# A change to a kernel

A Trainium2 kernel in raw Bass for eight cores. Each change is traced through the code before it is run; then its result is given, and at the end why.

## The inputs

From the reference program:

~~~python
kernel_name = 'mk_seq_preln_d1_jaxref_1024_7ed302'
def setup_inputs(seed: int = 0):
    np.random.seed(seed)
    _w = jnp.asarray
    def _L0_attn_setup():
        import jax, jax.numpy as jnp
        import numpy as np
        H = 16
        LN_EPS = 1e-05
        def _layernorm(x, g, b):
            mu = jnp.mean(x, axis=-1, keepdims=True)
            var = jnp.mean(jnp.square(x - mu), axis=-1, keepdims=True)
            return (x - mu) * jax.lax.rsqrt(var + LN_EPS) * g + b
        key = jax.random.key(seed)
        ks = jax.random.split(key, 4)
        B, T, D = (32, 1024, 1024)
        s = 1.0 / np.sqrt(D)
        return {'x': jax.random.normal(ks[0], (B, T, D), dtype=jnp.float32), 'ln_g': jnp.ones((D,), jnp.float32), 'ln_b': jnp.zeros((D,), jnp.float32), 'Wq': jax.random.normal(ks[1], (D, D), dtype=jnp.float32) * s, 'bq': jnp.zeros((D,), jnp.float32), 'Wk': jax.random.normal(ks[2], (D, D), dtype=jnp.float32) * s, 'bk': jnp.zeros((D,), jnp.float32), 'Wv': jax.random.normal(ks[3], (D, D), dtype=jnp.float32) * s, 'bv': jnp.zeros((D,), jnp.float32)}
    _L0_attn_in = _L0_attn_setup()
    def _L0_ffn_setup():
        import jax, jax.numpy as jnp
        import numpy as np
        DIM = 1024
        HIDDEN = 3072
        SCALE = 1.0 / 127.0
        def _dequant(w_int, dtype):
            return w_int.astype(dtype) * jnp.asarray(SCALE, dtype)
        key = jax.random.key(seed)
        k_x, k_g, k_u, k_d = jax.random.split(key, 4)
        x = jax.random.normal(k_x, (4, 2048, DIM), dtype=jnp.float32)
        w_gate = jax.random.randint(k_g, (HIDDEN, DIM), -127, 128, dtype=jnp.int32)
        w_up = jax.random.randint(k_u, (HIDDEN, DIM), -127, 128, dtype=jnp.int32)
        w_down = jax.random.randint(k_d, (DIM, HIDDEN), -127, 128, dtype=jnp.int32)
        return {'x': x, 'w_gate': w_gate, 'w_up': w_up, 'w_down': w_down}
    _L0_ffn_in = _L0_ffn_setup()
    _d = {
        "L0_attn_x": _L0_attn_in["x"],
        "L0_attn_ln_g": _L0_attn_in["ln_g"],
        "L0_attn_ln_b": _L0_attn_in["ln_b"],
        "L0_attn_Wq": _L0_attn_in["Wq"],
        "L0_attn_bq": _L0_attn_in["bq"],
        "L0_attn_Wk": _L0_attn_in["Wk"],
        "L0_attn_bk": _L0_attn_in["bk"],
        "L0_attn_Wv": _L0_attn_in["Wv"],
        "L0_attn_bv": _L0_attn_in["bv"],
        "L0_ffn_w_gate": _L0_ffn_in["w_gate"],
        "L0_ffn_w_up": _L0_ffn_in["w_up"],
        "L0_ffn_w_down": _L0_ffn_in["w_down"],
    }
    _x0 = _d["L0_attn_x"]
    _d["L0_attn_x"] = jax.random.normal(jax.random.fold_in(jax.random.key(seed), 1), (16, 2048, 1024), dtype=_x0.dtype)
    del _x0
    return _d
~~~

## The kernel

This version passes the check below. Parts that the changes do not touch are left out, as marked.

~~~python
import numpy as np
import concourse.bass as bass
import concourse.mybir as mybir
from concourse.bass_utils import run_bass_kernel_spmd
F32 = mybir.dt.float32
BF16 = mybir.dt.bfloat16
I32 = mybir.dt.int32
AF = mybir.ActivationFunctionType
AX = mybir.AxisListType
OP = mybir.AluOpType
NCORES = 8
T = 2048
D = 1024
HID = 3072
NSEQ = 2
TOK = NSEQ * T
NCH = TOK // 128
CPS = T // 128
# ... lines 19 to 27 stand in the diff
    def __init__(self, nc):
        self.nc = nc
        self.queue = {e: [] for e in self.ENGINES}
        self.count = {}
        self.handle = {}
        for name in self.SIGNAL.values():
            self._sem(name)
# ... lines 35 to 43 left out
    def op(self, eng, fn, *after, signal=True):
        if not signal:
            self.queue[eng].append((_flat(after), fn, None, 0))
            return None
        h, tok = self._bump(self.SIGNAL[eng], 1)
        self.queue[eng].append((_flat(after), fn, h, 1))
        return tok
    def dma(self, eng, sem, out, in_, *after):
        h, tok = self._bump("d_" + sem, 16)
        self.queue[eng].append((_flat(after), lambda e: e.dma_start(out=out, in_=in_), h, 16))
        return tok
# ... lines 55 to 72 left out
def _flat(tokens):
    out = []
    for t in tokens:
        if t is None:
# ... lines 77 to 79 left out
        else:
            out.append(t)
    return out
class Slots:
    def __init__(self, n):
        self.n = n
        self.free = [[] for _ in range(n)]
def build():
    nc = bass.Bass("TRN2", target_bir_lowering=False)
    def din(name, shape, dt=F32):
        return nc.dram_tensor(name, shape, dt, kind="ExternalInput").ap()
    def scratch(name, shape, dt):
        return nc.dram_tensor(name, shape, dt, kind="Internal").ap()
    x_in = din("x", [TOK, D])
    g_in = din("ln_g", [128, NDT])
    b_in = din("ln_b", [128, NDT])
    w_in = {w: din("W" + w, [NDT, 128, D]) for w in "qkv"}
# ... lines 97 to 110 stand in the diff
    s_m = scratch("s_m", [NSEQ, D], F32)
    arena = nc.alloc_sbuf_tensor("arena", [128, 207 * KB], mybir.dt.uint8)
    base = nc.lookup_mloc(arena).addr
    def A(name, shape, dt, kb):
        return nc.alloc_sbuf_tensor_at(name, shape, dt, offset=base + int(kb * KB)).ap()
    ident = A("ident_f", [128, 128], F32, 0)
    ones = A("ones", [128, 128], F32, 0.5)
    identb = A("ident_b", [128, 128], BF16, 1)
    st = A("st", [128, NCH, 12], F32, 1.25)
    st3 = A("st3", [128, NCH, 6], F32, 2.75)
# ... lines 121 to 126 left out
    bst = A("bst", [128, 2, 12], F32, 4)
    rq = A("rq", [128, 2, 16], F32, 4.25)
    mrow = A("mrow", [NDT, NSEQ, 128], F32, 4.5)
    att = A("att", [128, NSEQ, NDT, 130], F32, 8)
# ... lines 131 to 145 stand in the diff
    xt = A("xt", [128, 8, 2, NDT, 128], BF16, 128.5)
    x1 = A("x1", [128, 2, D], F32, 160.5)
    wkst = A("wkst", [128, NDT, D], F32, 84.5)
    t1 = A("t1", [128, D], F32, 168.5)
    hl1 = A("hl1", [128, 2, D], BF16, 172.5)
    bk_bc = A("bk_bc", [128, D], F32, 176.5)
    bv_bc = A("bv_bc", [128, D], F32, 180.5)
# ... lines 153 to 174 stand in the diff
    pfree = [[] for _ in range(8)]
    turn = [0]
    def next_bank():
        i = turn[0] % 4
        turn[0] += 1
        return i
    def mm(out, lhsT, rhs, start, stop, *after, signal=False):
        return P.op("tensor", lambda e: e.matmul(out, lhsT, rhs, start=start, stop=stop,
                                                 skip_group_check=True), *after, signal=signal)
    def group(pairs, *after, bank=None):
        i = next_bank() if bank is None else bank
        tok = None
        for n, (lhsT, rhs) in enumerate(pairs):
            last = n == len(pairs) - 1
            tok = mm(pb[i], lhsT, rhs, n == 0, last, *((list(after) + pfree[i]) if n == 0 else ()),
                     signal=last)
        return i, tok
    def dve(fn, *after):
        return P.op("vector", fn, *after)
    def act(fn, *after):
        return P.op("scalar", fn, *after)
    def pool(fn, *after):
        return P.op("gpsimd", fn, *after)
    xs = Slots(4)
    xtok = {}
    def load_x(c, i):
        xtok[c] = P.dma("sync", f"x{i}", xbuf(i), x_in[c * 128:(c + 1) * 128, :], xs.free[i])
    load_x(0, 0)
    c_id = P.dma("gpsimd", "c0", ident, ident_in[:, :])
# ... lines 204 to 208 left out
    def moments(src, dst, i, *after):
        a = dve(lambda e: e.bn_stats(out=bst[:, i, 0:6], in_=src[:, 0:512]), *after, bfree[i])
        b = dve(lambda e: e.bn_stats(out=bst[:, i, 6:12], in_=src[:, 512:1024]))
        g = dve(lambda e: e.bn_aggr(out=dst[:, 0:2],
                                    in_=bst[:, i, :].rearrange("p (g x) -> p g x", x=6)), a, b)
        bfree[i] = [g]
        return g
# ... lines 216 to 229 left out
    tfree = [[], []]
    hlfree = [[], []]
    def normal(src, scale, shift, j, *after):
        t, hl = tbuf[j], hlbuf[j]
        a = act(lambda e: e.activation(out=t, in_=src, func=AF.Identity, bias=shift, scale=scale),
                *after, tfree[j])
        b = dve(lambda e: e.tensor_copy(out=hl[:, 0], in_=t), a, hlfree[j])
        d = dve(lambda e: e.tensor_sub(out=hl[:, 1], in0=t, in1=hl[:, 0]), b)
        tfree[j] = [d]
        return a, d
    def turned(j, ready, dst, *after):
        hl = hlbuf[j]
        out = []
        for v in range(2):
            for k in range(NDT):
                tok = P.op("tensor", lambda e, v=v, k=k: e.transpose(
                    pbb[v][:, k * 128:(k + 1) * 128], hl[:, v, k * 128:(k + 1) * 128], identb),
                    *((ready, c_idb, pfree[6 + v]) if k == 0 else ()), signal=k == NDT - 1)
            flat = dst[:, v].rearrange("p a b -> p (a b)")
            if v == 0:
                m = act(lambda e, flat=flat, v=v: e.copy(flat, pbb[v]), tok, *after)
            else:
                m = dve(lambda e, flat=flat, v=v: e.tensor_copy(out=flat, in_=pbb[v]), tok, *after)
            pfree[6 + v] = [m]
            out.append(m)
        hlfree[j] = [tok]
        return out
# ... lines 257 to 260 left out
    def weight_pair(w, slot, k, buf, ld):
        hi = act(lambda e: e.activation(out=wsl[slot][:, 0, k, :], in_=buf, func=AF.Copy,
                                        scale=g_col[:, k:k + 1]), ld, c_g, wfree[slot])
        lo = dve(lambda e: e.scalar_tensor_tensor(out=wsl[slot][:, 1, k, :], in0=buf,
# ... lines 265 to 276 left out
    def weight_tile(w, slot, k):
        i = nst[0] % 2
        nst[0] += 1
        buf = stage[:, i, :]
# ... lines 281 to 283 left out
        stg.free[i] = [wtok[w][-1]]
    wsum = {}
    wtok = {w: [] for w in "qkv"}
    def bias_row(w, dst, src, banks=(None, None)):
        nonlocal accfree
        ld = P.dma("sync", "brow" + w, dst, src.partition_broadcast(128))
        out = []
        for h in range(2):
            hs = slice(h * 512, (h + 1) * 512)
            i, tok = group([(ones, acc[:, hs])], c_ones, wsum[w], bank=banks[h])
            m = dve(lambda e, i=i, hs=hs: e.tensor_add(out=dst[:, hs], in0=dst[:, hs], in1=pb[i]),
                    tok, ld)
            pfree[i] = [m]
            out.append(m)
        accfree = [tok]
        return out
    def bias_col(w):
        nonlocal accfree
        ld = P.dma("sync", "bqc", bq_in_col, bq_in[:, :])
        i = next_bank()
        for k in range(NDT):
            tok = mm(pb[i][:, k:k + 1], acc[:, k * 128:(k + 1) * 128], ones[:, 0:1], True, True,
                     *((wsum[w], pfree[i]) if k == 0 else ()), signal=k == NDT - 1)
        m = dve(lambda e: e.tensor_add(out=bq_col, in0=bq_in_col, in1=pb[i][:, 0:NDT]), tok, ld)
        pfree[i] = [m]
        accfree = [tok]
        return m
    def project(w, slot, tile, h, *after, bank=None):
        hs = slice(h * 512, (h + 1) * 512)
        pairs = []
        for k in range(NDT):
# ... lines 315 to 327 stand in the diff
    xstore = {}
    xready = {}
    kfree = [[], []]
    kstore = {}
# ... lines 332 to 335 left out
    def prep_a(c):
        sready[c] = stats(c, c % 4)
    def prep_b(c):
        s = st[:, c, :]
        a, nready[c] = normal(xbuf(c % 4), s[:, 7:8], s[:, 9:10], c % 2, sready[c][0])
        xs.free[c % 4] = [a]
    def prep_c(c):
        i = c % 8
        xready[c] = turned(c % 2, nready[c], xt[:, i], xts.free[i])
        xstore[c] = P.dma("gpsimd", f"xst{i}", s_xT[c],
                          xt[:, i].rearrange("p v a b -> p (v a b)"), xready[c])
    def max_done(s):
        out = []
        for h in range(2):
            i = next_bank()
            for j in range(4):
                k = 4 * h + j
                tok = P.op("tensor", lambda e, i=i, j=j, k=k: e.transpose(
                    pb[i][:, j * 128:(j + 1) * 128], kmax[:, s, k * 128:(k + 1) * 128], ident),
                    *((kmtok[s], c_id, pfree[i]) if j == 0 else ()), signal=j == 3)
            m = dve(lambda e, i=i, h=h: e.tensor_reduce(
                out=mcol[:, s, 4 * h:4 * h + 4], in_=pb[i].rearrange("p (a b) -> p a b", b=128),
                axis=AX.X, op=OP.max), tok)
# ... lines 359 to 364 left out
        pfree[i] = [m]
# ... lines 366 to 378 left out
    first = [next_bank(), next_bank()]
    for k in range(NDT):
# ... lines 381 to 385 left out
        for h in range(2):
            for n, (a, b) in enumerate(((0, 0), (0, 1), (1, 0))):
                tok = mm(pb[first[h]], xt[:, 0, a, k, :], wsl[0][:, b, k, h * 512:(h + 1) * 512],
                         k == 0 and n == 0, k == NDT - 1 and n == 2,
                         *((wtok["k"][k], xready[0]) if n == 0 else ()),
                         signal=k == NDT - 1 and n == 2)
# ... lines 392 to 408 left out
    klast = None
    for c in range(NCH):
# ... lines 411 to 416 left out
        ev = []
        for h in range(2):
            hs = slice(h * 512, (h + 1) * 512)
            pi, tok = early[c][h] if c in early else project("k", 0, xt[:, i], h, xready[c])
# ... lines 421 to 426 left out
        xts.free[i] = [tok, xstore[c]]
        klast = tok
# ... lines 429 to 444 left out
    kls = Slots(3)
    for i in range(3):
        kls.free[i] = []
    klk = {}
# ... lines 449 to 452 left out
    ekready = {}
    vready = {}
    attready = {}
    def load_k(c):
        i = c % 3
        klk[c] = P.dma("sync", f"kl{i}", kl[:, i, :], s_k[c * 128:(c + 1) * 128, :], kstore[c], kls.free[i])
# ... lines 459 to 468 left out
        kls.free[i] = [b]
# ... lines 470 to 473 left out
        ekready[c] = (b, estok)
    def attend(c):
        s, j = c // CPS, c % 2
        b0 = 4 + 2 * s
        for p in range(NDT):
            tok = mm(pb[b0 + p // 4][:, (p % 4) * 128:(p % 4 + 1) * 128],
# ... lines 480 to 482 left out
                     signal=p == NDT - 1)
# ... lines 484 to 488 left out
    def sums_done(s):
        nonlocal esfree
        i = next_bank()
        for p in range(NDT):
            tok = mm(pb[i][:, p:p + 1], esum[:, p * 128:(p + 1) * 128], ones[:, 0:1], True, True,
                     *((estok, c_ones, pfree[i]) if p == 0 else ()), signal=p == NDT - 1)
        esfree = [tok]
        r = dve(lambda e: e.reciprocal(out=rk[:, s, :], in_=pb[i][:, 0:NDT]), tok)
        pfree[i] = [r]
        rkready[s] = r
    def attend_done(s, last):
# ... lines 500 to 502 left out
        for n in range(2):
            for q in range(2):
                ps = slice(64 * q, 64 * q + 64)
                m = dve(lambda e, n=n, q=q, ps=ps: e.tensor_tensor(
                    out=att[ps, s, 4 * n:4 * n + 4, 64 * q:64 * q + 64],
                    in0=pb[b0 + n][ps, :].rearrange("p (a b) -> p a b", b=128)[:, :, 64 * q:64 * q + 64],
                    in1=rk[ps, s, 4 * n:4 * n + 4].unsqueeze(2).to_broadcast([64, 4, 64]),
                    op=OP.mult), r, last, c_att)
                out.append(m)
            pfree[b0 + n] = [out[-2], out[-1]]
        attready[s] = out
    for c in range(4):
        load_xt(32 + c, c)
# ... lines 516 to 521 stand in the diff
        if c + 4 < NCH:
            load_xt(32 + c + 4, c + 4)
        if c + 2 < NCH:
            load_k(c + 2)
        ev = []
        for h in range(2):
            hs = slice(h * 512, (h + 1) * 512)
            pi, tok = project("v", 1, xt[:, i], h, xready[c])
            m = dve(lambda e, pi=pi, hs=hs, c=c: e.tensor_add(
                out=vs[:, c % 2, hs], in0=pb[pi], in1=bv_bc[:, hs]), tok, c_bv, vfree[c % 2])
            pfree[pi] = [m]
            ev.append(m)
            if h == 0 and c > 0:
                attend(c - 1)
            if h == 0 and (c + 1) % CPS == 0:
                sums_done(c // CPS)
            if h == 0 and c + 1 < NCH:
                exps(c + 1)
        vready[c] = ev
        xts.free[i] = [tok]
        if 1 <= c <= NDT:
# ... lines 543 to 590 stand in the diff
        src = pb[b][:, 0:130 * m_].rearrange("p (a b) -> p a b", b=130)
        a = dve(lambda e: e.reciprocal(out=r.rearrange("p (a b) -> p a b", b=2), in_=src[:, :, 128:130]), tok)
        m = dve(lambda e: e.tensor_tensor(
            out=yt[:, 384 * n:384 * n + 128 * m_].rearrange("p (a l) -> p a l", l=64),
            in0=src[:, :, 0:128].rearrange("p a (h l) -> p a h l", l=64),
            in1=r.rearrange("p (a b) -> p a b", b=2).unsqueeze(3).to_broadcast([128, m_, 2, 64]),
            op=OP.mult), a, ytfree)
        pfree[b] = [m]
# ... lines 599 to 651 stand in the diff
            pairs = []
            for d in range(NDT):
                for a, v in ((0, 0), (0, 1), (1, 0)):
                    pairs.append((wsl[0][:, a, d, es], xt[:, s0:s0 + 4, v, d, :]))
            pi, tok = group(pairs, wtok["q"][-1], [xready[4 * b + j] for j in range(4)])
            i = nq % 3
            nq += 1
            m = act(lambda e, pi=pi, i=i, k=k: e.activation(out=qs[:, i, :], in_=pb[pi], func=AF.Exp,
                                                            bias=bq_col[:, k:k + 1]), tok, c_bq, qfree[i])
# ... lines 661 to 758 stand in the diff
    return nc
_NC_CACHE = {}
def kernel(**inputs):
    def arr(name, dt=np.float32):
        return np.asarray(inputs[name], dtype=dt)
    x = np.ascontiguousarray(arr("L0_attn_x"))
    B = x.shape[0]
    per = B // NCORES
    if "main" not in _NC_CACHE:
        _NC_CACHE["main"] = build()
    nc = _NC_CACHE["main"]
    def cols(v):
# ... lines 771 to 779 stand in the diff
        "Wq": wt("L0_attn_Wq"),
        "Wk": wt("L0_attn_Wk"),
        "Wv": wt("L0_attn_Wv"),
# ... lines 783 to 790 stand in the diff
    for c in range(NCORES):
        m = dict(common)
        m["x"] = np.ascontiguousarray(x[c * per:(c + 1) * per].reshape(per * x.shape[1], x.shape[2]))
        in_maps.append(m)
    res = run_bass_kernel_spmd(nc, in_maps, core_ids=list(range(NCORES)))
    out = np.concatenate([np.asarray(r["out"]) for r in res.results], axis=0)
    return out.reshape(B, x.shape[1], x.shape[2])
~~~

## The check

Each version is built for the chip and then run in the instruction-level simulator with its race detector on. The run must end, and the outputs must be finite and agree with the reference within bounds. A version can fail by a data race, a semaphore race, a deadlock, NaN or inf, wrong values, a read of memory that it has not written, or a refusal by the build. The simulator fills memory that was never written with NaN and refuses most reads of bytes that still belong to an earlier tile. The race detector takes semaphore waits and drains, with what follows from them, as order. Queue order serves between TensorE's matmuls and transposes, except in the row-tile case below; on another engine it does not order a compute instruction's write after an earlier compute instruction's read, whatever the distance. It also counts as data races, when nothing orders them, two engines on one PSUM bank and 32-partition quadrant, reads included; two matmuls from different row tiles of one tiling mode into one bank and quadrant; and two Pool instructions in which different Q7 cores both read or both write the same 16 partitions, the cores being counted from each operand's start partition. A wait on an engine's compute instruction covers its earlier compute instructions. Most reads of SBUF or PSUM bytes last written under another tensor's name are refused, padding included.

## Change 1, to the kernel above

~~~diff
--- before.py
+++ after.py
@@ -19,9 +19,22 @@
 NDT = D // 128
 NHC = HID // 128
 NBLK = TOK // 512
+NPAIR = NHC // 2
+NSB = TOK // 1024
 EPS = 1e-5
 QS = 1.0 / 127.0
 KB = 1024
+SEQ = (3, 2, 1, 5, 4, 7, 6)
+BANK = {3: "P", 2: "Q", 1: "R", 5: "P", 4: "Q", 7: "R", 6: "T"}
+ASUM = {1: (11, 22, OP.add), 2: (21, 22, OP.add), 5: (11, 12, OP.add),
+        6: (21, 11, OP.subtract), 7: (12, 22, OP.subtract)}
+BSUM = {1: (11, 22, OP.add), 3: (12, 22, OP.subtract), 4: (21, 11, OP.subtract),
+        6: (11, 12, OP.add), 7: (21, 22, OP.add)}
+APLAIN = {3: 11, 4: 22}
+BPLAIN = {2: 11, 5: 22}
+APLACE = {1: 0, 2: 1, 5: 2, 6: 3, 7: 4, 3: 5, 4: 6}
+BPLACE = {1: 0, 3: 1, 4: 2, 6: 3, 7: 4, 2: 5, 5: 6}
+WBLOCK = {11: 5, 22: 6, 12: 7, 21: 8}
 class Prog:
     ENGINES = ("sync", "gpsimd", "vector", "scalar", "tensor")
     SIGNAL = {"tensor": "te", "vector": "dv", "scalar": "ac", "gpsimd": "po"}
@@ -97,14 +110,15 @@
     bq_in = din("bq", [128, NDT])
     bk_in = din("bk", [D])
     bv_in = din("bv", [D])
-    wgu_in = din("wgu", [NHC, 128, 2 * D], I32)
-    wd_in = din("wd", [128, NHC * D], I32)
+    wgu_in = din("wgu", [NPAIR, 2, 128, 4 * 512], I32)
+    wd_in = din("wd", [NPAIR, 128, 4 * 512], I32)
     ident_in = din("ident", [128, 128])
     out_hbm = nc.dram_tensor("out", [TOK, D], F32, kind="ExternalOutput").ap()
-    s_wgu = scratch("s_wgu", [NHC, 128, 2 * D], BF16)
-    s_wd = scratch("s_wd", [128, NHC * D], BF16)
+    s_wgu = scratch("s_wgu", [NPAIR, 2, 128, 7 * 512], BF16)
+    s_wd = scratch("s_wd", [7, 128, NPAIR, 512], BF16)
     s_xT = scratch("s_xT", [NCH, 128, 2 * D], BF16)
-    s_hT = scratch("s_hT", [NCH, 128, 2 * D], BF16)
+    s_n = scratch("s_n", [NSB, 7, 4, 128, D], BF16)
+    s_g = scratch("s_g", [NCH // 2, 7, 128, NPAIR, 256], BF16)
     s_k = scratch("s_k", [TOK, D], F32)
     s_qT = scratch("s_qT", [NDT, 128, TOK], F32)
     s_h = scratch("s_h", [TOK, D], F32)
@@ -131,15 +145,19 @@
     x0 = A("x0", [128, 2, D], F32, 16.5)
     t0 = A("t0", [128, D], F32, 24.5)
     hl0 = A("hl0", [128, 2, D], BF16, 28.5)
-    ht = A("ht", [128, 2, NDT, 128], BF16, 32.5)
-    qc = A("qc", [128, 2, NDT, 128], F32, 36.5)
-    rb = A("rb", [128, D], F32, 44.5)
-    yt = A("yt", [128, D], F32, 48.5)
     kst = A("kst", [128, 2, D], F32, 32.5)
     kmax = A("kmax", [128, NSEQ, D], F32, 40.5)
     ek = A("ek", [128, 2, D], F32, 32.5)
     vs = A("vs", [128, 2, D], F32, 40.5)
     esum = A("esum", [128, D], F32, 48.5)
+    qc = A("qc", [128, 2, NDT, 128], F32, 24.5)
+    rb = A("rb", [128, D], F32, 32.5)
+    yt = A("yt", [128, D], F32, 36.5)
+    ty = A("ty", [128, D], F32, 40.5)
+    nb = A("nb", [128, 4, 512], F32, 44.5)
+    nsum = A("nsum", [128, 2, 512], F32, 116.5)
+    npr = A("npr", [128, 2, 2, 512], BF16, 120.5)
+    wb = [A(f"wb{i}", [128, 9, 512], BF16, kb) for i, kb in enumerate((160.5, 169.5, 16.5))]
     wsl = [A(f"w{i}", [128, 2, NDT, D], BF16, 52.5 + 32 * i) for i in range(2)]
     stage = A("stage", [128, 2, D], F32, 116.5)
     acc = A("acc", [128, D], F32, 124.5)
@@ -153,22 +171,21 @@
     m_bc = A("m_bc", [128, NSEQ, D], F32, 184.5)
     kl = A("kl", [128, 3, D], F32, 192.5)
     qs = A("qs", [128, 3, 512], F32, 192.5)
-    wd_a = A("wd_a", [128, 16, D], BF16, 52.5)
-    ring = A("ring", [128, 6, 2, NDT, 128], BF16, 84.5)
-    ost = A("ost", [128, 2, 512], F32, 108.5)
-    h1 = A("h1", [128, 2, D], F32, 112.5)
-    h_b = A("h_b", [128, 4, 2, 512], BF16, 120.5)
-    h_a = A("h_a", [128, 16, 2, 512], BF16, 128.5)
-    hx = A("hx", [128, 4, 2, NDT, 128], BF16, 160.5)
-    wd_b = A("wd_b", [128, 8, D], BF16, 176.5)
-    h_c = A("h_c", [128, 4, 2, 512], BF16, 192.5)
-    gt = A("gt", [128, 3, 512], F32, 200.5)
+    nx = [A(f"nx{i}", [128, 4, 2, 4, 128], BF16, 160.5 + 8 * i if i < 4 else 84.5 + 8 * (i - 4))
+          for i in range(7)]
+    ring = [A(f"ring{i}", [128, 7, 4, 128], BF16, kb) for i, kb in enumerate((108.5, 198.5, 52.5, 59.5))]
+    hf = A("hf", [128, 9, 512], F32, 66.5)
+    ho = A("ho", [128, 7, 4, 2, 128], BF16, 128.5)
+    ps = A("ps", [128, 2, 3, 512], F32, 142.5)
+    gt = [A(f"gt{i}", [128, 512], F32, kb) for i, kb in enumerate((124.5, 126.5, 154.5, 156.5))]
+    wdn = [A(f"wdn{i}", [128, NPAIR, 512], BF16, kb)
+           for i, kb in enumerate((16.5, 28.5, 40.5, 160.5, 172.5, 84.5, 96.5))]
+    hring = [A(f"hr{i}", [128, NPAIR, 2, 128], BF16, kb)
+             for i, kb in enumerate((108.5, 198.5, 116.5, 52.5, 58.5, 64.5, 70.5))]
+    h1 = [A(f"h1{i}", [128, 2, D], F32, kb) for i, kb in enumerate((184.5, 76.5))]
+    ost = A("ost", [128, 4, 512], F32, 128.5)
     def xbuf(i):
         return x0[:, i, :] if i < 2 else x1[:, i - 2, :]
-    def hid(hc):
-        return h_a[:, hc] if hc < 16 else (h_b[:, hc - 16] if hc < 20 else h_c[:, hc - 20])
-    def wdown(hc):
-        return wd_a[:, hc] if hc < 16 else wd_b[:, hc - 16]
     pb = [nc.alloc_psum_tensor(f"pb{i}", [128, 512], F32).ap() for i in range(8)]
     pbb = [pb[6 + v].bitcast(BF16) for v in range(2)]
     P = Prog(nc)
@@ -315,13 +332,33 @@
             for a, b in ((0, 0), (0, 1), (1, 0)):
                 pairs.append((tile[:, a, k, :], wsl[slot][:, b, k, hs]))
         return group(pairs, wtok[w][-1], *after, bank=bank)
-    cast = []
-    def cast_piece(n):
-        if n < NHC:
-            cast.append(P.dma("gpsimd", "cast", s_wgu[n], wgu_in[n]))
-        elif n < NHC + 12:
-            s = slice((n - NHC) * 2 * D, (n - NHC + 1) * 2 * D)
-            cast.append(P.dma("gpsimd", "cast", s_wd[:, s], wd_in[:, s]))
+    wbs = Slots(3)
+    wbl = {}
+    wbsum = {}
+    wgu_st = {}
+    wd_st = {}
+    NPIECE = 3 * NPAIR
+    def piece_load(n):
+        i = n % 3
+        src = wgu_in[n // 2, n % 2] if n < 2 * NPAIR else wd_in[n - 2 * NPAIR]
+        wbl[n] = P.dma("gpsimd", f"wb{i}", wb[i][:, 5:9, :].rearrange("p a b -> p (a b)"), src, wbs.free[i])
+    def piece_sum(n):
+        buf = wb[n % 3]
+        sums, place = (ASUM, APLACE) if n < 2 * NPAIR else (BSUM, BPLACE)
+        wbsum[n] = [dve(lambda e, m=m, a=a, b=b, op=op: e.tensor_tensor(
+            out=buf[:, place[m], :], in0=buf[:, WBLOCK[a], :], in1=buf[:, WBLOCK[b], :], op=op),
+            wbl[n], wbs.free[n % 3]) for m, (a, b, op) in sums.items()]
+    def piece_store(n):
+        i = n % 3
+        if n < 2 * NPAIR:
+            t = P.dma("sync", f"wbs{i}", s_wgu[n // 2, n % 2], wb[i][:, 0:7, :].rearrange("p a b -> p (a b)"),
+                      wbsum[n])
+            wgu_st[n] = t
+        else:
+            t = P.dma("sync", f"wbs{i}", s_wd[:, :, n - 2 * NPAIR, :].transpose([1, 0, 2]), wb[i][:, 0:7, :],
+                      wbsum[n])
+            wd_st[n - 2 * NPAIR] = t
+        wbs.free[i] = [t]
     sready = {}
     nready = {}
     xts = Slots(8)
@@ -516,6 +553,10 @@
     for c in range(2):
         load_k(c)
     exps(0)
+    kend = [klast, kfree[0], kfree[1], tfree, hlfree, ev, xs.free]
+    for i in range(3):
+        wbs.free[i] = kend
+    piece_load(0)
     c_bq = None
     for c in range(NCH):
         i = c % 8
@@ -543,48 +584,56 @@
             weight_tile("q", 0, c - 1)
         if c == NDT + 1:
             c_bq = bias_col("q")
-        if c % 2 == 0:
-            cast_piece(c)
-            cast_piece(c + 1)
+        for n in range(max(c, 2 * c - 28), max(c + 1, 2 * c - 26)):
+            if n + 1 < NPIECE:
+                piece_load(n + 1)
+            piece_sum(n)
+            if n > 0:
+                piece_store(n - 1)
+    piece_store(NPIECE - 1)
     attend(NCH - 1)
     vlast = tok
-    cast_piece(32)
-    cast_piece(33)
-    cast_piece(34)
-    cast_piece(35)
+    klast3 = list(kls.free[0]) + list(kls.free[1]) + list(kls.free[2])
+    vend = [vlast, vready[NCH - 1], klast3]
     qstore = {}
     hstore = {}
-    htstore = {}
     qcs = Slots(2)
     qcl = {}
     rbfree = []
     ytfree = []
-    htfree = []
+    tyfree = []
+    nbfree = []
     rbtok = {}
     yparts = {}
-    hready = {}
-    n3 = {}
-    first_y = [True]
-    def y_load(c):
-        nonlocal rbfree
-        i = c % 2
-        extra = [attready[1], ekready[NCH - 1][1]] if first_y[0] else []
-        first_y[0] = False
-        load_x(c, i)
+    yorder = [8 * b + 4 * h + j for b in range(NSB) for j in range(4) for h in range(2)]
+    ystart = [attready[1], ekready[NCH - 1][1], vend, wbs.free]
+    ysl = {c: n % 2 for n, c in enumerate(yorder)}
+    nstore = {}
+    nbtok = {}
+    nsfree = [[ystart], [ystart]]
+    npfree = [[ystart], [ystart]]
+    nread = []
+    def y_fetch(c):
+        i = ysl[c]
+        extra = ystart if c in yorder[:2] else []
+        xtok[c] = P.dma("sync", f"x{i}", x0[:, i, :], x_in[c * 128:(c + 1) * 128, :], xs.free[i], extra)
         qcl[c] = P.dma("sync", f"qc{i}", qc[:, i], s_qT[:, :, c * 128:(c + 1) * 128].transpose([1, 0, 2]),
                        [qstore[(k, c // 4)] for k in range(NDT)], qcs.free[i], extra)
-        rbtok[c] = act(lambda e: e.activation(out=rb, in_=xbuf(i), func=AF.Identity,
+    def y_base(c):
+        nonlocal rbfree
+        i = ysl[c]
+        rbtok[c] = act(lambda e: e.activation(out=rb, in_=x0[:, i, :], func=AF.Identity,
                                               bias=st[:, c, 8:9], scale=st[:, c, 10:11]),
-                       xtok[c], sready[c], rbfree, extra)
+                       xtok[c], sready[c], rbfree, ystart if c == yorder[0] else [])
         xs.free[i] = [rbtok[c]]
         yparts[c] = []
     def y_part(c, n):
         nonlocal ytfree
-        s, i = c // CPS, c % 2
-        b = 4 + n % 2
-        ps = range(3 * n, min(3 * n + 3, NDT))
-        m_ = len(ps)
-        for j, p in enumerate(ps):
+        s, i = c // CPS, ysl[c]
+        b = 6 + n % 2
+        heads = range(3 * n, min(3 * n + 3, NDT))
+        m_ = len(heads)
+        for j, p in enumerate(heads):
             tok = mm(pb[b][:, j * 130:(j + 1) * 130], qc[:, i, p, :], att[:, s, p, :], j == 0, True,
                      *((qcl[c], attready[s], pfree[b]) if j == 0 else ()), signal=j == m_ - 1)
         r = rq[:, n % 2, 0:2 * m_]
@@ -599,53 +648,128 @@
         yparts[c].append(m)
         if n == 2:
             qcs.free[i] = [tok]
+    ytok = {}
     def y_sum(c):
-        nonlocal ytfree, rbfree
+        nonlocal ytfree
         m = pool(lambda e: e.tensor_add(out=rb, in0=rb, in1=yt), yparts[c], rbtok[c])
         ytfree = [m]
-        hready[c] = m
+        ytok[c] = m
         hstore[c] = P.dma("gpsimd", "hst", s_h[c * 128:(c + 1) * 128, :], rb, m)
+    def y_var(c):
+        s = st3[:, c, :]
+        g = moments(rb, s, ysl[c], ytok[c])
+        ytok[c] = dve(lambda e: e.tensor_scalar_add(out=s[:, 2:3], in0=s[:, 1:2], scalar1=EPS), g)
+    def y_root(c):
+        s = st3[:, c, :]
+        ytok[c] = act(lambda e: e.activation(out=s[:, 3:4], in_=s[:, 2:3], func=AF.Sqrt), ytok[c])
+    def y_scale(c):
+        s = st3[:, c, :]
+        q = dve(lambda e: e.reciprocal(out=s[:, 4:5], in_=s[:, 3:4]), ytok[c])
+        ytok[c] = dve(lambda e: e.tensor_scalar(out=s[:, 5:6], in0=s[:, 4:5], scalar1=s[:, 0:1],
+                                                scalar2=-1.0, op0=OP.mult, op1=OP.mult), q)
     def y_norm(c):
         nonlocal rbfree
         s = st3[:, c, :]
-        g = moments(rb, s, c % 2, hready[c])
-        v = dve(lambda e: e.tensor_scalar_add(out=s[:, 2:3], in0=s[:, 1:2], scalar1=EPS), g)
-        r = act(lambda e: e.activation(out=s[:, 3:4], in_=s[:, 2:3], func=AF.Sqrt), v)
-        q = dve(lambda e: e.reciprocal(out=s[:, 4:5], in_=s[:, 3:4]), r)
-        n = dve(lambda e: e.tensor_scalar(out=s[:, 5:6], in0=s[:, 4:5], scalar1=s[:, 0:1], scalar2=-1.0,
-                                          op0=OP.mult, op1=OP.mult), q)
-        a, n3[c] = normal(rb, s[:, 4:5], s[:, 5:6], 0, n)
+        a = act(lambda e: e.activation(out=ty, in_=rb, func=AF.Identity, bias=s[:, 5:6], scale=s[:, 4:5]),
+                ytok[c], tyfree)
+        ytok[c] = a
         rbfree = [a, hstore[c]]
     def y_turn(c):
-        nonlocal htfree
-        ev = turned(0, n3[c], ht, htfree)
-        htstore[c] = P.dma("gpsimd", "htst", s_hT[c], ht.rearrange("p v a b -> p (v a b)"), ev)
-        htfree = [htstore[c]]
-    def y_steps(c):
-        def four():
-            y_sum(c)
-            y_norm(c)
-        def five():
-            if c + 1 < NCH:
-                y_load(c + 1)
-        return [lambda: y_part(c, 0), lambda: y_part(c, 1), lambda: y_part(c, 2), four, five,
-                lambda: y_turn(c)]
-    qfree = [[klk[NCH - 3 + i]] for i in range(3)]
-    for i in range(3):
-        qfree[i] = list(kls.free[0]) + list(kls.free[1]) + list(kls.free[2])
+        nonlocal tyfree
+        toks = []
+        for h in range(2):
+            for k in range(4):
+                tok = P.op("tensor", lambda e, h=h, k=k: e.transpose(
+                    pb[6 + h][:, k * 128:(k + 1) * 128], ty[:, (4 * h + k) * 128:(4 * h + k + 1) * 128], ident),
+                    *((ytok[c], c_id, pfree[6 + h]) if k == 0 else ()), signal=k == 3)
+            toks.append(tok)
+        tyfree = [tok]
+        ytok[c] = toks
+    def y_blocks(c):
+        half = c % 8 // 4
+        for h in range(2):
+            m = act(lambda e, h=h: e.copy(nb[:, 2 * half + h, :], pb[6 + h]), ytok[c][h], nbfree)
+            pfree[6 + h] = [m]
+            nbtok[(half, h)] = m
+    nblock = {11: 0, 21: 1, 12: 2, 22: 3}
+    def y_product(b, j, n):
+        nonlocal nbfree, nread
+        i = n % 2
+        if n < 7:
+            m = SEQ[n]
+            ready = list(nbtok.values())
+            if m in BSUM:
+                x, y, op = BSUM[m]
+                src = nsum[:, i, :]
+                ready = dve(lambda e: e.tensor_tensor(out=src, in0=nb[:, nblock[x], :],
+                                                      in1=nb[:, nblock[y], :], op=op), ready, nsfree[i])
+            else:
+                src = nb[:, nblock[BPLAIN[m]], :]
+            hi = act(lambda e: e.copy(npr[:, i, 0, :], src), ready, npfree[i])
+            nread.append((src, hi, ready))
+        if n > 0:
+            src, hi, ready = nread.pop(0)
+            k = (n - 1) % 2
+            lo = dve(lambda e: e.tensor_sub(out=npr[:, k, 1, :], in0=src, in1=npr[:, k, 0, :]), hi, ready,
+                     npfree[k])
+            nsfree[k] = [lo, hi]
+            nstore[(b, n - 1, j)] = P.dma("gpsimd", f"npr{k}", s_n[b, n - 1, j],
+                                          npr[:, k].rearrange("p v t -> p (v t)"), lo)
+            npfree[k] = [nstore[(b, n - 1, j)]]
+            nbfree = [lo, hi]
+    def y_steps(b):
+        out = []
+        for n, c in enumerate(yorder[8 * b:8 * b + 8]):
+            g = 8 * b + n
+            nxt = yorder[g + 1] if g + 1 < NCH else None
+            def begin(c=c, nxt=nxt):
+                if nxt is not None:
+                    y_fetch(nxt)
+                y_part(c, 0)
+            def norm(c=c, nxt=nxt):
+                y_norm(c)
+                if nxt is not None:
+                    y_base(nxt)
+            out += [begin, lambda c=c: y_part(c, 1), lambda c=c: y_part(c, 2), lambda c=c: y_sum(c),
+                    lambda c=c: y_var(c), lambda c=c: y_root(c), lambda c=c: y_scale(c), norm,
+                    lambda c=c: y_turn(c), lambda c=c: y_blocks(c)]
+            if n % 2 == 1:
+                out += [lambda j=n // 2, m=m: y_product(b, j, m) for m in range(8)]
+        return out
+    class Steps:
+        def __init__(self, steps, calls):
+            self.steps, self.calls, self.done, self.turn = steps, calls, 0, 0
+        def __call__(self):
+            self.turn += 1
+            upto = min(len(self.steps), len(self.steps) * self.turn // self.calls)
+            while self.done < upto:
+                self.steps[self.done]()
+                self.done += 1
+    rfree = [[vend], [vend], [], []]
+    rld = {}
+    def load_ring(n):
+        i = n % 4
+        k = n % (2 * NPAIR)
+        rld[n] = P.dma("sync", f"ring{i}", ring[i].rearrange("p m a b -> p (m a b)"), s_wgu[k // 2, k % 2],
+                       wgu_st[k], rfree[i])
+    nxfree = [[vend, wbs.free] for _ in range(7)]
+    nxld = {}
+    def load_nx(b, n):
+        nxld[(b, n)] = P.dma("sync", f"nx{n}", nx[n].rearrange("p j v a t -> p j (v a t)"),
+                             s_n[b, n].transpose([1, 0, 2]), [nstore[(b, n, j)] for j in range(4)], nxfree[n])
+    qfree = [[klast3] for _ in range(3)]
     nq = 0
     def load_q_block(b):
         for j in range(4):
             load_xt(64 + 4 * b + j, 4 * b + j)
     load_q_block(0)
     load_q_block(1)
-    steps = []
+    fill = None
     for b in range(NBLK):
-        if b == 4:
-            y_load(0)
-            for c in range(4):
-                f = y_steps(c)
-                steps += [f[0], f[1], f[2], f[3], f[4], None, f[5], None]
+        if b == 2:
+            y_fetch(yorder[0])
+            y_base(yorder[0])
+            fill = Steps(y_steps(0), 44)
         s0 = 4 * (b % 2)
         for k in range(NDT):
             es = slice(k * 128, (k + 1) * 128)
@@ -661,98 +785,210 @@
             pfree[pi] = [m]
             qstore[(k, b)] = P.dma("gpsimd", f"qst{i}", s_qT[k, :, b * 512:(b + 1) * 512], qs[:, i, :], m)
             qfree[i] = [qstore[(k, b)]]
-            if steps:
-                f = steps.pop(0)
-                if f is not None:
-                    f()
+            if fill:
+                fill()
         for j in range(4):
             xts.free[s0 + j] = [tok]
         if b + 2 < NBLK:
             load_q_block(b + 2)
     qlast = tok
-    wlast = cast[-1]
-    rfree = [[vlast] for _ in range(6)]
-    rld = {}
-    def load_ring(n):
-        i = n % 6
-        rld[n] = P.dma("sync", f"ring{i}", ring[:, i].rearrange("p g a b -> p (g a b)"), s_wgu[n % NHC],
-                       wlast, rfree[i])
-    hxfree = []
-    hxld = {}
-    def load_hx(b):
-        hxld[b] = [P.dma("sync", f"hx{j}", hx[:, j].rearrange("p v a b -> p (v a b)"), s_hT[4 * b + j],
-                         htstore[4 * b + j], hxfree) for j in range(4)]
-    for n in range(6):
-        load_ring(n)
-    load_hx(0)
-    steps = [f for c in range(4, NCH) for f in y_steps(c)]
-    wdl = [P.dma("sync", "wda", wd_a.rearrange("p a b -> p (a b)"), s_wd[:, 0:16 * D], wlast, qlast),
-           P.dma("sync", "wdb", wd_b.rearrange("p a b -> p (a b)"), s_wd[:, 16 * D:], wlast)]
+    rfree[2] = [qlast]
+    rfree[3] = [qlast]
+    load_ring(0)
+    load_ring(1)
+    for n in range(7):
+        load_nx(0, n)
+    load_ring(2)
+    load_ring(3)
+    bank6 = [0]
+    psfree = [[qlast, qfree], [qlast, qfree]]
+    nset = [0]
+    def strassen(pairs_of, after_of, use12, use21, use11, use22, step):
+        k = nset[0] % 2
+        nset[0] += 1
+        s3, s2, s1 = ps[:, k, 0, :], ps[:, k, 1, :], ps[:, k, 2, :]
+        free = psfree[k]
+        bank, tok, kept = {}, {}, {}
+        for m in SEQ:
+            r = BANK[m]
+            first = r not in bank
+            if first:
+                bank[r] = bank6[0] % 6
+                bank6[0] += 1
+            i = bank[r]
+            pairs = pairs_of(m)
+            for n, (lhsT, rhs) in enumerate(pairs):
+                last = n == len(pairs) - 1
+                t = mm(pb[i], lhsT, rhs, first and n == 0, last,
+                       *((after_of(m), pfree[i] if first else kept[r]) if n == 0 else ()), signal=last)
+            tok[m] = t
+            if m == 3:
+                kept[r] = act(lambda e, i=i: e.copy(s3, pb[i]), t, free)
+            elif m == 2:
+                kept[r] = act(lambda e, i=i: e.copy(s2, pb[i]), t, free)
+                diff = pool(lambda e: e.tensor_sub(out=s3, in0=s3, in1=s2), kept["P"], kept["Q"])
+            elif m == 1:
+                kept[r] = act(lambda e, i=i: e.copy(s1, pb[i]), t, free)
+                both = pool(lambda e: e.tensor_add(out=s1, in0=s1, in1=s3), kept["R"], diff)
+            elif m == 5:
+                p_read = use12(i, t)
+            elif m == 4:
+                q_read = use21(i, t)
+                a = dve(lambda e, i=i: e.tensor_add(out=s2, in0=pb[i], in1=s3), t, diff)
+                b = dve(lambda e, j=bank["P"]: e.tensor_sub(out=s2, in0=s2, in1=pb[j]), a, tok[5])
+                pfree[bank["P"]] = [p_read, b]
+                pfree[i] = [q_read, a]
+            elif m == 7:
+                c = dve(lambda e, i=i: e.tensor_add(out=s2, in0=pb[i], in1=s2), t, b)
+                pfree[i] = [c]
+                u11 = use11(s2, c)
+            else:
+                c = dve(lambda e, i=i: e.tensor_add(out=s1, in0=pb[i], in1=s1), t, both)
+                pfree[i] = [c]
+                u22 = use22(s1, c)
+            step(m, t)
+        psfree[k] = [u11, u22, a, both]
+    hblock = {11: 0, 12: 1, 21: 2, 22: 3}
+    hffree = [[] for _ in range(9)]
+    hofree = [[] for _ in range(7)]
+    gtfree = [[qfree], [qfree], [qfree], [qfree]]
+    gstore = {}
+    lastmm = [None]
+    wdl = {}
+    hld = {}
+    hrfree = [[] for _ in range(7)]
+    def load_down(n, *after):
+        wdl[n] = P.dma("sync", f"wdn{n}", wdn[n].rearrange("p a b -> p (a b)"),
+                       s_wd[BPLACE[SEQ[n]]].rearrange("p a b -> p (a b)"), list(wd_st.values()), *after)
+    def load_hr(n):
+        j, k = divmod(n, 7)
+        hld[n] = P.dma("sync", f"hr{n % 7}", hring[n % 7].rearrange("p a v t -> p (a v t)"),
+                       s_g[j, k].rearrange("p a b -> p (a b)"),
+                       [gstore[(j // 4, p, k)] for p in range(NPAIR)], hrfree[n % 7])
+    for b in range(NSB):
+        fill = Steps(y_steps(b + 1), 150) if b + 1 < NSB else None
+        if b == NSB - 1:
+            yend = [nsfree, npfree, nbfree, tyfree, ytfree, rbfree, qcs.free, xs.free]
+            for n in range(3):
+                load_down(n, yend)
+            hrfree[2] = yend
+        for p in range(NPAIR):
+            n = (b * NPAIR + p) * 2
+            gtok = {}
+            htok = {}
+            def operands(n):
+                return lambda m: [(ring[n % 4][:, APLACE[m], k, :], nx[SEQ.index(m)][:, :, v, k, :])
+                                  for k in range(4) for v in range(2)]
+            def silu(q, t, src, *after):
+                gtok[q] = act(lambda e: e.activation(out=gt[q], in_=src, func=AF.Silu, scale=QS), t, gtfree[q],
+                              *after)
+                return gtok[q]
+            def gated(q, t, src):
+                htok[q] = dve(lambda e: e.scalar_tensor_tensor(
+                    out=hf[:, q, :], in0=src, scalar=QS, in1=gt[q], op0=OP.mult, op1=OP.mult),
+                    t, gtok[q], hffree[q])
+                gtfree[q] = [htok[q]]
+                return htok[q]
+            def step(m, t):
+                lastmm[0] = t
+                if fill:
+                    fill()
+                if p == NPAIR - 1 and step.u == 1:
+                    nxfree[SEQ.index(m)] = [t]
+                    if b + 1 < NSB:
+                        load_nx(b + 1, SEQ.index(m))
+            for u, use in enumerate((silu, gated)):
+                step.u = u
+                strassen(operands(n + u), lambda m, n=n + u: (rld[n], nxld[(b, SEQ.index(m))]),
+                         lambda i, t: use(2, t, pb[i]), lambda i, t: use(1, t, pb[i]),
+                         lambda src, t: use(0, t, src), lambda src, t: use(3, t, src), step)
+                rfree[(n + u) % 4] = [lastmm[0]]
+                if n + u + 4 < 2 * NPAIR * NSB:
+                    load_ring(n + u + 4)
+            reads = {q: [] for q in range(4)}
+            for k, m in enumerate(SEQ):
+                if m in ASUM:
+                    x, y, op = ASUM[m]
+                    x, y = hblock[x], hblock[y]
+                    q = 4 + list(ASUM).index(m)
+                    src = hf[:, q, :]
+                    ready = pool(lambda e, src=src, x=x, y=y, op=op: e.tensor_tensor(
+                        out=src, in0=hf[:, x, :], in1=hf[:, y, :], op=op), htok[x], htok[y], hffree[q])
+                    reads[x].append(ready)
+                    reads[y].append(ready)
+                else:
+                    q = hblock[APLAIN[m]]
+                    src = hf[:, q, :]
+                    ready = htok[q]
+                src = src.rearrange("p (j t) -> p j t", t=128)
+                hi = act(lambda e, src=src, k=k: e.copy(ho[:, k, :, 0, :], src), ready, hofree[k])
+                lo = dve(lambda e, src=src, k=k: e.tensor_sub(out=ho[:, k, :, 1, :], in0=src,
+                                                              in1=ho[:, k, :, 0, :]), hi, ready, hofree[k])
+                if q >= 4:
+                    hffree[q] = [lo]
+                else:
+                    reads[q].append(lo)
+                gstore[(b, p, k)] = P.dma(
+                    "gpsimd", f"ho{k}", s_g[4 * b:4 * b + 4, k, :, p, :].transpose([1, 0, 2]),
+                    ho[:, k].rearrange("p j v t -> p j (v t)"), lo)
+                hofree[k] = [gstore[(b, p, k)]]
+            for q in range(4):
+                hffree[q] = reads[q]
+    hend = [lastmm[0], hffree, hofree, gtfree, psfree]
+    hrfree[0] = [rfree[0]]
+    hrfree[1] = [rfree[1]]
+    for i in range(3, 7):
+        hrfree[i] = hend
     h1s = Slots(2)
+    h1s.free = [hend, hend]
     h1ld = {}
-    def load_h1(c):
-        i = c % 2
-        h1ld[c] = P.dma("sync", f"h1{i}", h1[:, i, :], s_h[c * 128:(c + 1) * 128, :], hstore[c], h1s.free[i])
-    gfree = [[], [], []]
-    hfree = [qlast, qfree[0], qfree[1], qfree[2]]
-    ofree = [[], []]
+    ofree = [hend, hend, hend, hend]
     outs = []
-    for b in range(NBLK):
-        hready_b = {}
-        for hc in range(NHC):
-            n = b * NHC + hc
-            gi = n % 3
-            banks = []
-            for u in range(2):
-                pairs = []
-                for k in range(NDT):
-                    for v in range(2):
-                        pairs.append((ring[:, n % 6, u, k, :], hx[:, :, v, k, :]))
-                banks.append(group(pairs, rld[n], hxld[b]))
-                if u == 0:
-                    sg = act(lambda e, gi=gi, i=banks[0][0]: e.activation(
-                        out=gt[:, gi, :], in_=pb[i], func=AF.Silu, scale=QS), banks[0][1], gfree[gi])
-                    pfree[banks[0][0]] = [sg]
-            rfree[n % 6] = [banks[1][1]]
-            mu = dve(lambda e, gi=gi, i=banks[1][0]: e.scalar_tensor_tensor(
-                out=gt[:, gi, :], in0=pb[i], scalar=QS, in1=gt[:, gi, :], op0=OP.mult, op1=OP.mult),
-                banks[1][1], sg)
-            pfree[banks[1][0]] = [mu]
-            dst = hid(hc)
-            hi = act(lambda e, gi=gi, dst=dst: e.copy(dst[:, 0], gt[:, gi, :]), mu, hfree)
-            lo = dve(lambda e, gi=gi, dst=dst: e.tensor_sub(out=dst[:, 1], in0=gt[:, gi, :], in1=dst[:, 0]), hi)
-            gfree[gi] = [lo]
-            hready_b[hc] = lo
-            if n + 6 < NBLK * NHC:
-                load_ring(n + 6)
-            if steps:
-                steps.pop(0)()
-        hxfree = [banks[1][1]]
-        if b == 0:
-            load_h1(0)
-            load_h1(1)
-        if b + 1 < NBLK:
-            load_hx(b + 1)
-        for tc in range(4):
-            c = 4 * b + tc
-            for half in range(2):
-                hs = slice(half * 512, (half + 1) * 512)
-                pairs = []
-                for hc in range(NHC):
-                    for v in range(2):
-                        pairs.append((hid(hc)[:, v, tc * 128:(tc + 1) * 128], wdown(hc)[:, hs]))
-                pi, tok = group(pairs, [hready_b[hc] for hc in range(NHC)], wdl)
-                m = dve(lambda e, pi=pi, half=half, c=c, hs=hs: e.scalar_tensor_tensor(
-                    out=ost[:, half, :], in0=pb[pi], scalar=QS, in1=h1[:, c % 2, hs],
-                    op0=OP.mult, op1=OP.add), tok, h1ld[c], ofree[half])
-                pfree[pi] = [m]
-                o = P.dma("gpsimd", f"out{half}", out_hbm[c * 128:(c + 1) * 128, hs], ost[:, half, :], m)
-                ofree[half] = [o]
-                outs.append(o)
-            h1s.free[c % 2] = [m]
-            if c + 2 < NCH:
-                load_h1(c + 2)
-        hfree = [tok]
+    def load_h1(j):
+        i = j % 2
+        for h in range(2):
+            c = 8 * (j // 4) + 4 * h + j % 4
+            h1ld[(j, h)] = P.dma("sync", f"h1{i}{h}", h1[i][:, h, :], s_h[c * 128:(c + 1) * 128, :],
+                                 hstore[c], h1s.free[i])
+    for n in range(3):
+        load_hr(n)
+    load_down(3, hend)
+    load_hr(3)
+    load_down(4, hend)
+    load_hr(4)
+    load_down(5, hend)
+    load_hr(5)
+    load_down(6, hend)
+    load_hr(6)
+    load_h1(0)
+    load_h1(1)
+    for j in range(NCH // 2):
+        last = []
+        def write(q, t, src, j=j):
+            h, w = q // 2, q % 2
+            c = 8 * (j // 4) + 4 * h + j % 4
+            ws = slice(w * 512, (w + 1) * 512)
+            m = dve(lambda e: e.scalar_tensor_tensor(out=ost[:, q, :], in0=src, scalar=QS,
+                                                     in1=h1[j % 2][:, h, ws], op0=OP.mult, op1=OP.add),
+                    t, h1ld[(j, h)], ofree[q])
+            o = P.dma("gpsimd", f"out{q}", out_hbm[c * 128:(c + 1) * 128, ws], ost[:, q, :], m)
+            ofree[q] = [o]
+            outs.append(o)
+            last.append(m)
+            return m
+        def step(m, t, j=j):
+            n = 7 * j + SEQ.index(m)
+            hrfree[n % 7] = [t]
+            if n + 7 < 7 * (NCH // 2):
+                load_hr(n + 7)
+        strassen(lambda m, j=j: [(hring[SEQ.index(m)][:, p, v, :], wdn[SEQ.index(m)][:, p, :])
+                                 for p in range(NPAIR) for v in range(2)],
+                 lambda m, j=j: (hld[7 * j + SEQ.index(m)], wdl[SEQ.index(m)]),
+                 lambda i, t: write(1, t, pb[i]), lambda i, t: write(2, t, pb[i]),
+                 lambda src, t: write(0, t, src), lambda src, t: write(3, t, src), step)
+        h1s.free[j % 2] = last
+        if j + 2 < NCH // 2:
+            load_h1(j + 2)
     P.op("sync", lambda e: e.nop(), outs, signal=False)
     with nc.Block() as block:
         P.emit(block)
@@ -771,9 +1007,12 @@
         return np.ascontiguousarray(v.reshape(NDT, 128).T)
     def wt(name):
         return np.ascontiguousarray(arr(name).T).reshape(NDT, 128, D)
-    gu = np.stack([arr("L0_ffn_w_gate", np.int32), arr("L0_ffn_w_up", np.int32)])
-    gu = gu.reshape(2, NHC, 128, NDT, 128).transpose(1, 4, 0, 3, 2)
-    wd = arr("L0_ffn_w_down", np.int32).reshape(D, NHC, 128).transpose(2, 1, 0)
+    def blocks(w):
+        w = w.reshape(2, NPAIR, 128, 2, 4, 128).transpose(0, 3, 1, 5, 4, 2)
+        return np.stack([w[0, 0], w[1, 1], w[0, 1], w[1, 0]], axis=2)
+    gu = np.stack([blocks(arr("L0_ffn_w_gate", np.int32)), blocks(arr("L0_ffn_w_up", np.int32))], axis=1)
+    wd = arr("L0_ffn_w_down", np.int32).T.reshape(2, NPAIR, 128, 2, 512)
+    wd = np.stack([wd[0, :, :, 0], wd[1, :, :, 1], wd[0, :, :, 1], wd[1, :, :, 0]], axis=2)
     common = {
         "ln_g": cols(arr("L0_attn_ln_g")),
         "ln_b": cols(arr("L0_attn_ln_b")),
@@ -783,8 +1022,8 @@
         "bq": cols(arr("L0_attn_bq")),
         "bk": arr("L0_attn_bk"),
         "bv": arr("L0_attn_bv"),
-        "wgu": np.ascontiguousarray(gu).reshape(NHC, 128, 2 * D),
-        "wd": np.ascontiguousarray(wd).reshape(128, NHC * D),
+        "wgu": np.ascontiguousarray(gu).reshape(NPAIR, 2, 128, 4 * 512),
+        "wd": np.ascontiguousarray(wd).reshape(NPAIR, 128, 4 * 512),
         "ident": np.eye(128, dtype=np.float32),
     }
     in_maps = []
~~~

### Trace

1. Hunks in order.
- Constants: `SEQ`, `BANK`, sum tables, placement tables. NPAIR=12, NSB=4.
- DRAM: `wgu_in`, `wd_in`, `s_wgu`, `s_wd` reshaped; `s_hT` gives way to `s_n` and `s_g`.
- SBUF: `qc`, `rb`, `yt` move to 24.5–40.5; `ty`, `nb`, `nsum`, `npr`, `wb`, `nx`, `ring`, `hf`, `ho`, `ps`, `gt`, `wdn`, `hring`, `h1`, `ost` are new or moved.
- Weight casting becomes load with cast, DVE sums and store (`piece_*`), semaphores `wb{i}` and `wbs{i}`.
- V loop: pieces run inside it. The y phase is reordered, on banks 6 and 7, with `y_product` storing to `s_n`.
- FFN: `strassen` on banks 0–5, then the down product; host packing changes.

2. Strassen algebra. In the gate product A is weight (rows are hidden halves) and B is activation. M1=(A11+A22)(B11+B22), M2=(A21+A22)B11, M3=A11(B12−B22), M4=A22(B21−B11), M5=(A11+A12)B22, M6=(A21−A11)(B11+B12), M7=(A12−A22)(B21+B22). The tables match. C12=M3+M5, C21=M2+M4, C11=M1+M4−M5+M7, C22=M1−M2+M3+M6.
Bank P holds M3, then M5 with `first` false. The start flag is false, so M5 accumulates on M3: C12. Q likewise gives C21. R holds M1, then M7 accumulates: M1+M7. T holds M6.
s3=M3−M2 after `diff`; s1=M1+M3−M2. For m=4, s2=Q+s3=M2+M4+M3−M2=M3+M4; minus P (M3+M5) gives M4−M5. For m=7, adding R gives C11. For m=6, adding s1 gives C22. The values are right.

3. Do flags hold? Each bank's first matmul has start true and the bank holds one group. The middle stop flag followed by start=False keeps the written bits, which by the Trainium skill's PSUM page a `first_mm` matmul clears and the stop flag does not. Reading between the parts is a synchronised read; M5 waits `kept["P"]`, M4 `kept["Q"]`, M7 `kept["R"]`.

4. Scratch hazards in one set. `diff` reads s2 and writes s3. At m=4 `a` writes s2 after `diff`. `both` reads s3 and writes s1, waiting `diff`. `psfree=[u11,u22,a,both]`: s3's last readers are `a` and `both`; u11 and u22 read s2 and s1. Next use waits on all. In DVE, `b` waits `a`, `c` waits `b`. Bank P is freed by `p_read` and `b`; in the down product `write` returns the DVE op. Could Act's `use12` read P while DVE's `b` reads P? For the gate, `use12` is silu on ScalarE reading bank P after tok[5]. `b` is DVE reading the same bank P after `a` and tok[5]; `a` waits t of M4 and `diff`. Is silu(2) ordered before `b`? Neither `a` nor `b` waits `p_read`. M4's matmuls wait `after_of(4)` and `kept["Q"]`, the copy of M2, which precedes silu in the ScalarE queue. So nothing orders the silu read of P against DVE's read of P.
Similarly silu(1) at Q: `q_read` waits t of M4, and `a` waits t of M4 and `diff`; both read bank Q. ScalarE and VectorE both start on the same token, on the same bank and all four quadrants.

5. Does any wait intervene there? `use21(i, t)` is `silu(1, t, pb[i])`, giving `act(..., t, gtfree[1], *after)`. `a = dve(... in0=pb[i] ..., t, diff)`. `diff` is a Pool op on copies of M3 and M2; it precedes M4 and is unrelated to silu. No token from silu reaches `a`. In the first unit (u=0, gate) this occurs for b=0, p=0 and for all 48 gate products. For u=1 `gated` is DVE and the same engine reads both, so no conflict there. The check counts two engines on one PSUM bank and quadrant as a race, reads included.

6. Is the order closed the other way, silu waiting on `a`? Its only tokens are t (TensorE), and `gtfree[1]`, either `[qfree]` DMAs or an earlier DVE `htok`. In program order the silu is issued before `a`, so no. Semaphore implications: `a` waits `diff`, which waits the act copies of M3 and M2, earlier than both silus. A count covering silu(2) would be needed. M4's act read is after M4; nothing covers it.
Silu takes near 186 ns plus 512 × 0.833 ns by the skill's ScalarE page, so the windows overlap in time as well.

7. Earlier places, met before the FFN. `wb` bufs: wb0 160.5–169.5 overlays x1 and t1; wb1 169.5–178.5 overlays t1, hl1 and `bk_bc`; wb2 16.5–25.5 overlays x0 and t0. `kend` holds klast, kfree, tfree, hlfree, ev, xs.free. Here `ev` is the last K chunk's bias adds, which read `bk_bc`, if that loop's `ev` is the one printed. `piece_load(0)` follows. Each wb write waits `wbs.free[i]`, and the sums wait the load. Piece count: c=0..27 gives one each (max(c,2c−28)=c to c+1), c=28: 28 to 30, c=31: 34 to 36. All 36 run.
The DVE sums write places 0–4 and read 5–8. For gate pieces stored 0:7 contains blocks 5 (A11) and 6 (A22); APLACE 3→5 and 4→6 fit. For down, BPLACE 2→5 and 5→6 fit.
The load of piece n+1 waits the store of n−2, issued at n−1's turn: fine.

8. The y phase on banks 6 and 7. `y_part` uses n=0,2 on bank 6, 1 on bank 7. `y_turn` waits `pfree`. `turned` of the layer norm ended earlier. `next_bank` uses 0–3 while `attend` used 4–7; `pfree` covers these. In `strassen` banks 0–5 wait `pfree[i]`.
`y_product`: the nsum sum waits all `nbtok`; `npr` hi waits `npfree`, and `nsfree` is the last readers. `nbfree=[lo,hi]` of the last product covers earlier DVE and Act reads. For n=7 the last lo runs. `src` closes over the call's local, sound. `y_base` writes rb after `rbfree`, set in `y_norm` from [a, hstore]; the `y_var` bn_stats read precedes a through tokens.

9. Space and overlays. `nx4..6` are 84.5–108.5, ring0 108.5–115.5, `nsum` 116.5–120.5, `npr` 120.5–124.5, gt 124.5–128.5, `ho` 128.5–142.5, `ps` 142.5–154.5, gt 154.5–158.5, ring1 198.5–205.5. `hf` 66.5–84.5 touches none. `ho` overlays `xt`, whose readers end at qlast; `hofree` starts empty, but the hi copy follows FFN matmuls in TensorE order, after qlast. `hf` over `wsl[0]` closes likewise.
`wdn3` 160.5–172.5 waits `hend`, past the last nx read.

10. Forecast. The weighing falls on step 4: for each gate product, ScalarE's silu and VectorE's `a` read bank Q after the same TensorE token with no wait between, a bank conflict of two readers certain to be unordered. The values are otherwise right and nothing earlier in the printed lines deadlocks or reads unwritten bytes. The race detector is expected to report the PSUM bank pair first.

Verdict before the run: it fails with a data race (chance of passing: 6 in 100).

### Result

The version failed with a data race.

~~~text
RaceCondition: Single-core race (core 0)
READ(nb_70) without proper synchronization with prior op WRITE(nb_70) which is DVE instruction #824, but this READ is only synchronized with DVE instructions through #823.
Prior Instruction I-5708 : DVE TensorTensor out=[dt.float32@nb_70_set:[[2048, 128], [1, 512]]] in=[dt.float32@nb_70_set:[[2048, 128], [1, 512]], dt.float32@nb_70_set+1536:[[2048, 128], [1, 512]]] op=AluOpType.add  update:S[dv]++1
Current Instruction I-5710 : DVE TensorTensor out=[dt.bfloat16@npr_72_set+1536:[[2048, 128], [1, 512]]] in=[dt.float32@nb_70_set:[[2048, 128], [1, 512]], dt.bfloat16@npr_72_set+1024:[[2048, 128], [1, 512]]] op=AluOpType.subtract  update:S[dv]++1
~~~

## Trying a fix

Writer I-5708 (DVE #824) adds `nb` blocks 0 and 3 (offset 1536 = 3×512): the M1 sum, n = 2. Its output should be `nsum`, yet it is `nb` block 0. The lambdas run at emission, but `src, hi, ready = nread.pop(0)` rebinds `src` in the same `y_product` call. Both the sum and the `hi` copy therefore take product n = 1's source, M2's plain `nb` block. Reader I-5710 is that product's `lo`, synchronized only through #823. Step 8's "sound" is wrong, and an added wait would leave wrong values. `src` must be bound in both lambdas, which is the cure at its origin. Steps 4 and 5 found a separate fault, silu and `a` unordered on bank Q; `a` must wait `q_read`, which also covers silu's earlier read of P.

~~~diff
--- before.py
+++ after.py
@@ -702,9 +702,9 @@
                 x, y, op = BSUM[m]
                 src = nsum[:, i, :]
-                ready = dve(lambda e: e.tensor_tensor(out=src, in0=nb[:, nblock[x], :],
+                ready = dve(lambda e, src=src: e.tensor_tensor(out=src, in0=nb[:, nblock[x], :],
                                                       in1=nb[:, nblock[y], :], op=op), ready, nsfree[i])
             else:
                 src = nb[:, nblock[BPLAIN[m]], :]
-            hi = act(lambda e: e.copy(npr[:, i, 0, :], src), ready, npfree[i])
+            hi = act(lambda e, src=src: e.copy(npr[:, i, 0, :], src), ready, npfree[i])
             nread.append((src, hi, ready))
         if n > 0:
@@ -835,5 +835,5 @@
             elif m == 4:
                 q_read = use21(i, t)
-                a = dve(lambda e, i=i: e.tensor_add(out=s2, in0=pb[i], in1=s3), t, diff)
+                a = dve(lambda e, i=i: e.tensor_add(out=s2, in0=pb[i], in1=s3), t, diff, q_read)
                 b = dve(lambda e, j=bank["P"]: e.tensor_sub(out=s2, in0=s2, in1=pb[j]), a, tok[5])
                 pfree[bank["P"]] = [p_read, b]
~~~

Each sum now writes its own `nsum` slot and each `hi` copies its own product, so the tokens already passed describe the real accesses. `q_read` is queued before `a`, and ScalarE's earlier silu on P is covered by the same count, so `b` is ordered too. No wait points to a later operation, so no deadlock arises, and space is unchanged. The remaining risk is a hidden overlay fault in left-out lines or accuracy of the Strassen sums. Chance of passing: 80 in 100.

The patched version passed the check.

The run confirms the patch: the binding of `src` cures the fault that the message named, at its origin. The `q_read` wait closes the silu conflict of steps 4 and 5, though no run tested that hunk alone. It gives up the overlap of the silus with `a` and `b` in the gate products, and in the up and down products it makes `a` wait for the VectorE instruction that `q_read` then names; Strassen's scheme and the pieces stay whole. The patched version was not run on a chip.

## Why change 1 failed

The rule that decides it is Python's closure rule, seen in the code: a lambda reads an enclosing function's variable when it is called, and `P.op` only queues it. The message confirms it. A chip would get wrong numbers as well, because the queued operands themselves are wrong on every schedule. Before the change there was no `y_product`, and so not this rebinding of `src`.

The second fault falls under the check's PSUM rule: two engines on one bank and quadrant need order between them, reads included.

The trace in hindsight. The outcome was forecast rightly, but by another cause: steps 4 to 6 rest on the PSUM reads in `strassen`.

Step 8 is false: "`src` closes over the call's local, sound". That local is rebound by the pop in every call with 0 < n < 7, before emission.

Step 10 is false: "The values are otherwise right". Its "report the PSUM bank pair first" is also false: the message names `nb_70`.

The second fault of steps 4 to 6 is real by the check's stated rule, though no message shows it.

To carry over. Where a builder queues lambdas for later emission, check every captured name for a rebinding before the lambda is called, such as a tuple unpacking from a pipeline list or the next pass of a loop, and resolve each operand with the value that the name has then.
